# A change to a kernel

A Trainium2 kernel in Tile. Each change is traced through the code before it is run; then its result is given, and at the end why.

## The inputs

The reference program's inputs, by name, type and shape:

~~~text
x: float32 [8, 1024, 512]
cond_1024: float32 [8, 512]
L0_cond_base_layer: float32 [512, 512]
L0_cond_w1: float32 [512, 512]
L0_cond_b1: float32 [512]
L0_cond_w2: float32 [512, 8192]
L0_cond_b2: float32 [8192]
L0_cond_ln_g: float32 [512]
L0_cond_ln_b: float32 [512]
L1_cond_weight: float32 [512, 512]
~~~

## The kernel

This version passes the check below. Lines that stand in the diff are not repeated here, as marked.

~~~python
from contextlib import ExitStack
import concourse.bass as bass
import concourse.tile as tile
from concourse import mybir
from concourse._compat import with_exitstack
F32 = mybir.dt.float32
F32R = mybir.dt.float32r
AF = mybir.ActivationFunctionType
ALU = mybir.AluOpType
AX = mybir.AxisListType
PSUM = bass.MemoryType.PSUM
P = 128
NB = 8
NT = 1024
D = 512
KC = D // P
HT = 512
NHALF = NT // HT
HD = D // 2
LN_EPS = 1e-5
# ... lines 21 to 27 stand in the diff
    nc = tc.nc
    def mm(*args, **kw):
        tc.keep_in_program_order(nc.tensor.matmul(*args, **kw))
# ... lines 31 to 36 stand in the diff
    big = ctx.enter_context(tc.tile_pool(name="big", bufs=9))
    dram = ctx.enter_context(tc.tile_pool(name="dram", bufs=1, space=bass.MemoryType.DRAM))
    acc = ctx.enter_context(tc.tile_pool(name="acc", bufs=4, space=PSUM))
    setup = ctx.enter_context(ExitStack())
    misc = setup.enter_context(tc.tile_pool(name="misc", bufs=2, space=PSUM))
    xps = setup.enter_context(tc.tile_pool(name="xps", bufs=1, space=PSUM))
    sp = setup.enter_context(tc.tile_pool(name="sp", bufs=1))
    def big_tile(name, dtype=F32):
        return big.tile([P, KC, D], dtype, tag="big", name=name)
    w_sb = cp.tile([P, KC, D], F32, name="w_sb")
    b_raw = big_tile("b_raw")
# ... lines 48 to 62 stand in the diff
    neg_a, neg_t, neg_d, neg_u, upper = (cst[:, 2 * P + i:2 * P + i + 1] for i in range(5))
# ... lines 64 to 80 stand in the diff
    bl = cp.tile([P, KC, D], F32R, name="bl")
    wsq = big_tile("wsq")
    ysT = cp.tile([P, KC, NB], F32, name="ysT")
    ysq = sp.tile([P, KC, 4, NB], F32, name="ysq")
    def right_tiles(name):
        h = npool.tile([P, 2, D], F32R, tag="nh", name=f"nh_{name}")
        l = npool.tile([P, 2, D], F32R, tag="nl", name=f"nl_{name}")
        return h, l
# ... lines 89 to 132 stand in the diff
    round_yw(1)
    twice_i(1)
    round_b(1)
# ... lines 136 to 142 stand in the diff
            mm(ps, s[:, k, c * P:(c + 1) * P], m, start=(k == 0 and i == 0),
               stop=(last and k == KC - 1 and i == 2))
    pg = [acc.tile([P, D], F32, tag="acc", name=f"pg_{c}") for c in range(KC)]
    def first_base(k, cs=range(KC)):
        for c in cs:
            base_mms(pg[c], c, k, n0[k], True)
# ... lines 149 to 155 stand in the diff
    class RowsProduct:
        def __init__(self, lhsT, rhs, name):
            pq = misc.tile([P, D], F32, tag="misc", name=f"pq_{name}")
            for j in range(KC):
# ... lines 160 to 166 stand in the diff
            for o in range(KC):
# ... lines 168 to 176 stand in the diff
        turn(pa[:, k, :], ae[:, k * P:(k + 1) * P], ident[:NB, :NB])
    for i, (s, m) in enumerate(((bh, n0[0][0]), (bh, n0[0][1]), (bl, n0[0][0]))):
# ... lines 179 to 225 stand in the diff
    work = ppool.tile([P, KC, D], F32R, tag="pl", name="work")
    turns = [0]
    def work_tile():
# ... lines 229 to 248 stand in the diff
        mm(pd, onesb[:, b, :], dst, start=True, stop=True)
        d_all[b] = pd
    def load_d(b):
        t = npool.tile([P, 2, D], F32, tag="d", name=f"d_{b}", bufs=1)
        for i in range(2):
            d_all[b + i] = t[:, i, :]
            nc.gpsimd.dma_start(t[:, i, :], d_out[b + i:b + i + 1, :].to_broadcast([P, D]))
    def n_half(b, j):
# ... lines 257 to 292 stand in the diff
    crow, b2r = rows[:, 0, :], rows[:, 1:3, :]
# ... lines 294 to 334 stand in the diff
            for i, w in enumerate((wh, wl)):
# ... lines 336 to 379 stand in the diff
                if k == 0:
# ... lines 381 to 417 stand in the diff
            for kk in range(2):
                for i, (a, m) in enumerate(((lh, rh), (lh, rl), (ll, rh))):
                    mm(bank, a[:, kk, at], m[:, kk, :], start=(first and kk == 0 and i == 0),
                       stop=(kk == 1 and i == 2), skip_group_check=not first)
        def unit(self):
            p, s = self.todo.pop(0)
            b, w, z = self.b, ("w", s), ("z", s)
            key = w if p in (1, 6, 7, 4) else z
            first = p in (1, 5, 2)
            if first:
                self.bank[key] = acc.tile([P, D], F32, tag="acc", name=f"pp_{b}_{p}_{s}")
            if (p, s) in ((1, 0), (6, 0)):
                i = b + (p == 6)
                q[i] = big_tile(f"q_{i}")
            bank = self.bank[key]
            self.product(p, s, bank, first)
            c11, c21 = q[b][:, s, :], q[b][:, 2 + s, :]
            c12, c22 = (q[b + 1][:, s, :], q[b + 1][:, 2 + s, :]) if b + 1 in q else (None, None)
# ... lines 436 to 455 stand in the diff
    ph, pl = {}, {}
# ... lines 457 to 543 stand in the diff
    def main(b, t, cuts=((0, D),)):
        s = xs[b, t // 2]
        at = slice((t % 2) * P, (t % 2 + 1) * P)
        for lo, hi in cuts:
            ps = po.tile([P, D], F32, tag="po", name=f"po_{b}_{t}_{lo}")
            for c in range(KC):
                for i, (u, m) in enumerate(((0, ph[b]), (0, pl[b]), (1, ph[b]))):
# ... lines 551 to 557 stand in the diff
    def at(b, t, f, *args):
        after.setdefault((b, t), []).append((f, args))
    def new_pair(b):
        pairs[b] = Pair(b)
    def ranks_22(b):
        for i in range(2):
            rank_p(po, "po", b + 1, 2 + i)
    def ranks_11(b):
# ... lines 566 to 579 stand in the diff
            at(*place(first - 6), load_d, b)
# ... lines 581 to 587 stand in the diff
        at(*place(first + 11), ranks_11, b)
        at(*place(first + 12), ranks_22, b)
        at(*place(first + 13), split_p, b, 0)
        at(*place(first + 13), split_p, b, 1)
        at(*place(first + 17), split_p, b + 1, 0)
        at(*place(first + 19), split_p, b + 1, 1)
    for b in range(NB):
        for t in range(NTT):
            last = b == NB - 1 and t == NTT - 1
            if t == 0 and b + 1 < NB:
                p_tiles(b + 1)
                if b == 0:
                    mask_t(1)
            main(b, t, ((0, D // 2), (D // 2, D)) if last else ((0, D),))
            i = b * NTT + t
            if t % 4 == 0 and i + 4 < NB * NTT:
                load_x(*divmod(i // 4 + 1, NHALF))
            if t % 2 == 0 and i + 4 < NB * NTT:
                split_x(*divmod(i // 2 + 2, NTT // 2))
            for f, args in after.get((b, t), ()):
                f(*args)
def kernel(**inputs):
    import numpy as np
    import concourse.bacc as bacc
    import concourse.tile as tile_
    from concourse.bass_utils import run_bass_kernel_spmd as run
    a = {k: np.asarray(v) for k, v in inputs.items()}
    f32 = np.float32
    def chunks(m):
        return np.ascontiguousarray(m.reshape(KC, P, -1).transpose(1, 0, 2))
    def cols(v):
        return v.reshape(KC, P).T
    cond = a["cond_1024"]
    small = np.concatenate(
        [cols(a["L0_cond_ln_g"]), cols(a["L0_cond_ln_b"]), cols(a["L0_cond_b1"]),
         cond.reshape(NB, KC, P).transpose(2, 1, 0).reshape(P, KC * NB),
         np.eye(P, dtype=f32)], axis=1)
    b2 = a["L0_cond_b2"].reshape(2, D, 4, 2)
    b2rows = np.zeros((4, 4, NB, 2, D), f32)
    b2rows[:, :2] = b2rows[:, 2:] = b2.transpose(2, 3, 0, 1)[:, :, None]
    b2rows = b2rows.reshape(P, 2, D)
    row = np.arange(P)
    rb, rm, rj = row % 8, (row // 8) % 4, row // 32
    rank = 2 * rj + rm % 2
    col = np.arange(P)
    ci, cs, cr = col // 32, (col // 8) % 4, col % 8
    consts = np.zeros((P, 2 * P + 5 + NB + 4), f32)
    for g in range(2):
        consts[:, g * P:(1 + g) * P] = ((rank[:, None] == cr[None])
                                        & (rb[:, None] == 4 * g + ci[None]))
    consts[:, 2 * P] = np.where(cs % 2 == 1, -1.0, 0.0)
    consts[:, 2 * P + 1] = np.where(cs >= 2, -1.0, 0.0)
    consts[:, 2 * P + 2] = np.where(row // 8 == 1, -1.0, 0.0)
    consts[:, 2 * P + 3] = np.where(rm >= 2, -1.0, 0.0)
    consts[:, 2 * P + 4] = rm < 2
    consts[:, 2 * P + 5:2 * P + 5 + NB] = (row[:, None] < 16) & (rb[:, None] == np.arange(NB)[None])
    consts[:, 2 * P + 5 + NB:] = row[:, None] // 32 == np.arange(4)[None]
    arrays = {
        "small": np.ascontiguousarray(small),
        "cond": np.ascontiguousarray(cond),
        "condrows": np.ascontiguousarray(np.broadcast_to(cond, (16, NB, D)).reshape(P, D)),
        "consts": consts,
        "weight": chunks(a["L1_cond_weight"]),
        "w1": chunks(a["L0_cond_w1"]),
        "baseT": chunks(a["L0_cond_base_layer"].T),
        "base": chunks(a["L0_cond_base_layer"]),
        "b2rows": b2rows,
        "w2": np.ascontiguousarray(
            a["L0_cond_w2"].reshape(KC, P, 2, D, 4, 2).transpose(2, 5, 0, 1, 4, 3)),
        "x": np.ascontiguousarray(
            a["x"].reshape(NB, NHALF, HT, KC, P).transpose(0, 1, 4, 3, 2)),
    }
    nc = bacc.Bacc("TRN2", target_bir_lowering=False, num_devices=1)
    args = [nc.dram_tensor(f"in_{n}", v.shape, mybir.dt.from_np(v.dtype), kind="ExternalInput").ap()
            for n, v in arrays.items()]
    o = nc.dram_tensor("out", (NB, NT, D), F32, kind="ExternalOutput").ap()
    with tile_.TileContext(nc) as tc:
        cond_resid_kernel(tc, *args, o)
    r = run(nc, [{f"in_{n}": v for n, v in arrays.items()}], core_ids=[0])
    return r.results[0]["out"]
~~~

## The check

Each version is built for the chip and then run in the instruction-level simulator with its race detector on. The run must end, and the outputs must be finite and agree with the reference within bounds. A version can fail by a data race, a semaphore race, a deadlock, NaN or inf, wrong values, a read of memory that it has not written, or a refusal by the build. The simulator fills memory that was never written with NaN and refuses most reads of bytes that still belong to an earlier tile. Tile gives a tile its slot at its first write; tiles of one tag take their slots in the order in which the code first writes them, while other ready work may be reordered; a deadlock over slots is found when the kernel is built.

## Change 1, to the kernel above

~~~diff
--- before.py
+++ after.py
@@ -21,7 +21,7 @@
 D_EPS = 1e-8
 SCALE = float(1.0 / D ** 0.5)
 NFILL = 4
-WARM = 9
+WARM = 12
 @with_exitstack
 def cond_resid_kernel(ctx: ExitStack, tc: tile.TileContext, small, cond, condrows, consts,
                       weight, w1, baseT, base, b2rows, w2, x, out):
@@ -31,6 +31,14 @@
     def turn(*args):
         tc.keep_in_program_order(nc.tensor.transpose(*args))
     pin = tc.keep_in_program_order
+    class InOrder:
+        on = True
+        def __init__(self, engine):
+            self.engine = engine
+        def __getattr__(self, op):
+            f = getattr(self.engine, op)
+            return lambda *a, **kw: pin(f(*a, **kw)) if InOrder.on else f(*a, **kw)
+    ve, se, sy = InOrder(nc.vector), InOrder(nc.scalar), InOrder(nc.sync)
     cp = ctx.enter_context(tc.tile_pool(name="cp", bufs=1))
     npool = ctx.enter_context(tc.tile_pool(name="npool", bufs=2))
     ppool = ctx.enter_context(tc.tile_pool(name="ppool", bufs=2))
@@ -48,15 +56,14 @@
     sm = cp.tile([P, 44 + P], F32, name="sm")
     scr = big_tile("scr")
     cnd, ae, xab, drow = scr[:NB, 0, :], scr[:NB, 1, :], scr[:, 2, :], scr[:, 3, :]
-    nc.sync.dma_start(sm, small)
-    nc.sync.dma_start(cnd, cond)
-    for k in range(0, KC, 2):
-        nc.sync.dma_start(w_sb[:, k:k + 2, :], weight[:, k:k + 2, :])
-        nc.sync.dma_start(b_raw[:, k:k + 2, :], baseT[:, k:k + 2, :])
+    sy.dma_start(sm, small)
+    sy.dma_start(cnd, cond)
+    for at in (slice(0, 1), slice(1, 2), slice(2, 4)):
+        sy.dma_start(w_sb[:, at, :], weight[:, at, :])
+        sy.dma_start(b_raw[:, at, :], baseT[:, at, :])
     w1_sb = big_tile("w1_sb")
-    nc.sync.dma_start(w1_sb, w1)
+    sy.dma_start(w1_sb, w1)
     cst = cp.tile([P, consts.shape[1]], F32, name="cst")
-    nc.sync.dma_start(cst, consts)
     lng, lnb, b1 = sm[:, 0:4], sm[:, 4:8], sm[:, 8:12]
     condT = sm[:, 12:44].rearrange("p (k b) -> p k b", b=NB)
     ident = sm[:, 44:44 + P]
@@ -64,17 +71,17 @@
     onehot = cst[:, 2 * P + 5:2 * P + 5 + 2]
     mask = cst[:, 2 * P + 5 + NB:2 * P + 5 + NB + 4]
     zero = sp.tile([P, P], mybir.dt.bfloat16, name="zero")
-    nc.vector.memset(zero, 0.0)
+    ve.memset(zero, 0.0)
     warm = misc.tile([P, D], F32, tag="misc", name="warm")
     for _ in range(WARM):
         mm(warm.rearrange("p (a c) -> p a c", c=P), zero,
            zero.unsqueeze(1).to_broadcast([P, D // P, P]), start=True, stop=True)
     eps_d = cp.tile([P, 1], F32, name="eps_d")
-    nc.vector.memset(eps_d, D_EPS)
+    ve.memset(eps_d, D_EPS)
     eps_l = cp.tile([NB, 1], F32, name="eps_l")
-    nc.vector.memset(eps_l, LN_EPS)
+    ve.memset(eps_l, LN_EPS)
     root = cp.tile([NB, 1], F32, name="root")
-    nc.scalar.activation(root, eps_l, AF.Sqrt)
+    se.activation(root, eps_l, AF.Sqrt)
     hT = sp.tile([P, KC, 2, 32], F32, name="hT")
     nc.gpsimd.memset(hT, 0.0)
     bh = cp.tile([P, KC, D], F32R, name="bh")
@@ -89,44 +96,44 @@
     right0 = [right_tiles(f"0_{j}") for j in range(2)]
     n0 = [tuple(t[:, k % 2, :] for t in right0[k // 2]) for k in range(KC)]
     def round_yw(k):
-        pin(nc.scalar.mul(n0[k][0], w_sb[:, k, :], ysT[:, k, 0:1]))
+        se.mul(n0[k][0], w_sb[:, k, :], ysT[:, k, 0:1])
     def rest_yw(k):
         h, l = n0[k]
-        pin(nc.vector.scalar_tensor_tensor(l, w_sb[:, k, :], ysT[:, k, 0:1], h.bitcast(F32),
-                                           ALU.mult, ALU.subtract))
+        ve.scalar_tensor_tensor(l, w_sb[:, k, :], ysT[:, k, 0:1], h.bitcast(F32),
+                                           ALU.mult, ALU.subtract)
     def twice_i(k):
         blk = b_raw[:, k, k * P:(k + 1) * P]
-        pin(nc.vector.scalar_tensor_tensor(blk, ident, 2.0, blk, ALU.mult, ALU.add))
-    def round_b(k, lo=0, hi=D, by=nc.scalar.copy):
-        pin(by(bh[:, k, lo:hi], b_raw[:, k, lo:hi]))
+        ve.scalar_tensor_tensor(blk, ident, 2.0, blk, ALU.mult, ALU.add)
+    def round_b(k, lo=0, hi=D, by=se.copy):
+        (by(bh[:, k, lo:hi], b_raw[:, k, lo:hi]))
     def rest_b(k):
-        pin(nc.vector.tensor_sub(bl[:, k, :], b_raw[:, k, :], bh[:, k, :].bitcast(F32)))
+        ve.tensor_sub(bl[:, k, :], b_raw[:, k, :], bh[:, k, :].bitcast(F32))
     def square_w(k):
-        pin(nc.scalar.activation(wsq[:, k, :], w_sb[:, k, :], AF.Square))
+        se.activation(wsq[:, k, :], w_sb[:, k, :], AF.Square)
     def newton_rsqrt(v, sd, shape, name):
         r = sp.tile(shape, F32, name=f"r_{name}")
-        pin(nc.vector.reciprocal(r, sd))
+        ve.reciprocal(r, sd)
         t = sp.tile(shape, F32, name=f"t_{name}")
-        pin(nc.vector.tensor_mul(t, r, r))
-        pin(nc.vector.tensor_mul(t, t, v))
-        pin(nc.vector.tensor_scalar(t, t, -0.5, 1.5, ALU.mult, ALU.add))
+        ve.tensor_mul(t, r, r)
+        ve.tensor_mul(t, t, v)
+        ve.tensor_scalar(t, t, -0.5, 1.5, ALU.mult, ALU.add)
         return r, t
-    pin(nc.vector.tensor_scalar_mul(ysT, condT, SCALE))
+    ve.tensor_scalar_mul(ysT, condT, SCALE)
     st = sp.tile([NB, 6], F32, name="st")
-    pin(nc.vector.bn_stats(st, cnd))
+    ve.bn_stats(st, cnd)
     mv = sp.tile([NB, 2], F32, name="mv")
-    pin(nc.vector.bn_aggr(mv, st))
+    ve.bn_aggr(mv, st)
     sd = sp.tile([NB, 1], F32, name="sd")
-    pin(nc.scalar.activation(sd, mv[:, 1:2], AF.Sqrt, bias=eps_l))
-    ve = sp.tile([NB, 1], F32, name="ve")
-    pin(nc.vector.tensor_scalar(ve, mv[:, 1:2], 1.0, LN_EPS, ALU.mult, ALU.add))
+    se.activation(sd, mv[:, 1:2], AF.Sqrt, bias=eps_l)
     round_yw(0)
-    r, t = newton_rsqrt(ve, sd, [NB, 1], "l")
+    ve_l = sp.tile([NB, 1], F32, name="ve_l")
+    ve.tensor_scalar(ve_l, mv[:, 1:2], 1.0, LN_EPS, ALU.mult, ALU.add)
+    r, t = newton_rsqrt(ve_l, sd, [NB, 1], "l")
     rstd = sp.tile([NB, 1], F32, name="rstd")
-    pin(nc.vector.tensor_mul(rstd, r, t))
-    pin(nc.vector.tensor_scalar(ae, cnd, mv[:, 0:1], rstd, ALU.subtract, ALU.mult))
+    ve.tensor_mul(rstd, r, t)
+    ve.tensor_scalar(ae, cnd, mv[:, 0:1], rstd, ALU.subtract, ALU.mult)
     twice_i(0)
-    round_b(0, 0, P, nc.vector.tensor_copy)
+    round_b(0, 0, P, ve.tensor_copy)
     round_b(0, P, D)
     rest_yw(0)
     rest_b(0)
@@ -136,7 +143,7 @@
     rest_yw(1)
     rest_b(1)
     ysr = ysT.unsqueeze(2).to_broadcast([P, KC, 4, NB])
-    pin(nc.vector.tensor_mul(ysq, ysr, ysr))
+    ve.tensor_mul(ysq, ysr, ysr)
     def base_mms(ps, c, k, nhl, last):
         h, l = nhl
         for i, (s, m) in enumerate(((bh, h), (bh, l), (bl, h))):
@@ -149,7 +156,7 @@
     q = {0: big_tile("q_0")}
     def keep_first(cs):
         for c in cs:
-            pin(nc.scalar.copy(q[0][:, c, :], pg[c]))
+            se.copy(q[0][:, c, :], pg[c])
     def tmp_tile(name, shape=(P, D), dtype=F32):
         t = npool.tile([P, 2, D], dtype, tag="n", name=name, bufs=4)
         return t[:, 0, :]
@@ -160,7 +167,7 @@
                 mm(pq[32 * j:32 * j + 32, :], lhsT[:, j].rearrange("p m b -> p (m b)"),
                    rhs[:, j, :], start=True, stop=True)
             self.q = tmp_tile(f"q_{name}")
-            pin(nc.scalar.copy(self.q, pq))
+            se.copy(self.q, pq)
             self.name = name
         def turned(self):
             pt = misc.tile([P, KC, P], F32, tag="misc", name=f"pt_{self.name}")
@@ -168,9 +175,9 @@
                 turn(pt[:, o, :], self.q[:, o * P:(o + 1) * P], ident)
             s = sp.tile([P, KC, NB], F32, name=f"s_{self.name}")
             for o in range(KC):
-                pin(nc.vector.tensor_reduce(
+                ve.tensor_reduce(
                     s[:, o, :], pt[:, o, :].rearrange("p (j m b) -> p m b j", j=KC, m=4)[:, 0],
-                    AX.X, ALU.add))
+                    AX.X, ALU.add)
             return s
     pa = misc.tile([P, KC, NB], F32, tag="misc", name="pa")
     for k in range(KC):
@@ -179,47 +186,42 @@
         for c in range(KC):
             mm(pg[c], s[:, 0, c * P:(c + 1) * P], m, start=(i == 0), stop=False)
     aeT = sp.tile([P, KC, 4, NB], F32, name="aeT")
-    pin(nc.vector.tensor_mul(aeT, pa.unsqueeze(2).to_broadcast([P, KC, 4, NB]),
-                             lng.unsqueeze(2).unsqueeze(3).to_broadcast([P, KC, 4, NB])))
-    pin(nc.vector.tensor_add(aeT, aeT,
-                             lnb.unsqueeze(2).unsqueeze(3).to_broadcast([P, KC, 4, NB])))
+    ve.tensor_mul(aeT, pa.unsqueeze(2).to_broadcast([P, KC, 4, NB]),
+                  lng.unsqueeze(2).unsqueeze(3).to_broadcast([P, KC, 4, NB]))
+    ve.tensor_add(aeT, aeT, lnb.unsqueeze(2).unsqueeze(3).to_broadcast([P, KC, 4, NB]))
+    for k in range(KC):
+        square_w(k)
     round_yw(2)
-    for k in range(2):
-        square_w(k)
     twice_i(2)
     round_b(2)
-    for k in range(2, KC):
-        square_w(k)
     rest_yw(2)
     rest_b(2)
+    first_base(1, (0, 1))
+    rv = RowsProduct(ysq, wsq, "v")
+    first_base(1, (2,))
+    rz = RowsProduct(aeT, w1_sb, "z")
+    first_base(1, (3,))
+    v = rv.turned()
+    sv = sp.tile([P, KC, NB], F32, name="sv")
+    se.activation(sv, v, AF.Sqrt, bias=eps_d)
+    se.activation(root, root, AF.Gelu)
+    ve.tensor_scalar(v, v, 1.0, D_EPS, ALU.mult, ALU.add)
+    z = rz.turned()
+    ve.tensor_add(z, z, b1.unsqueeze(2).to_broadcast([P, KC, NB]))
+    for r in range(2):
+        se.activation(
+            hT[:, :, r, :].rearrange("p k (u m b) -> p k u m b", u=2, m=2)[:, :, :, r],
+            z.unsqueeze(2).to_broadcast([P, KC, 2, NB]), AF.Gelu)
+    r, t = newton_rsqrt(v, sv, [P, KC, NB], "d")
+    dT = tmp_tile("dT").rearrange("p (k m b) -> p k m b", k=KC, m=16)
+    ve.tensor_mul(dT, r.unsqueeze(2).to_broadcast([P, KC, 16, NB]),
+                  t.unsqueeze(2).to_broadcast([P, KC, 16, NB]))
     round_yw(3)
     twice_i(3)
     round_b(3)
     rest_yw(3)
     rest_b(3)
-    first_base(1)
-    first_base(2, (0,))
-    rv = RowsProduct(ysq, wsq, "v")
-    first_base(2, (1, 2))
-    v = rv.turned()
-    sv = sp.tile([P, KC, NB], F32, name="sv")
-    pin(nc.scalar.activation(sv, v, AF.Sqrt, bias=eps_d))
-    pin(nc.scalar.activation(root, root, AF.Gelu))
-    pin(nc.vector.tensor_scalar(v, v, 1.0, D_EPS, ALU.mult, ALU.add))
-    r, t = newton_rsqrt(v, sv, [P, KC, NB], "d")
-    dT = tmp_tile("dT").rearrange("p (k m b) -> p k m b", k=KC, m=16)
-    pin(nc.vector.tensor_mul(dT, r.unsqueeze(2).to_broadcast([P, KC, 16, NB]),
-                             t.unsqueeze(2).to_broadcast([P, KC, 16, NB])))
-    rz = RowsProduct(aeT, w1_sb, "z")
-    first_base(2, (3,))
-    first_base(3, (0,))
-    z = rz.turned()
-    pin(nc.vector.tensor_add(z, z, b1.unsqueeze(2).to_broadcast([P, KC, NB])))
-    for r in range(2):
-        pin(nc.scalar.activation(
-            hT[:, :, r, :].rearrange("p k (u m b) -> p k u m b", u=2, m=2)[:, :, :, r],
-            z.unsqueeze(2).to_broadcast([P, KC, 2, NB]), AF.Gelu))
-    first_base(3, (1,))
+    first_base(2, (0, 1, 2))
     pdr = misc.tile([P, D], F32, tag="misc", name="pdr")
     for o in range(KC):
         turn(pdr[:, o * P:(o + 1) * P], dT[:, o].rearrange("p m b -> p (m b)"), ident)
@@ -229,20 +231,13 @@
         turns[0] += 1
         return work[:, turns[0] % KC, :]
     dh = work_tile()
-    pin(nc.scalar.copy(dh, pdr))
-    pin(nc.vector.tensor_copy(drow, pdr))
+    se.copy(dh, pdr)
+    ve.tensor_copy(drow, pdr)
     d_out = dram.tile([NB, D], F32, name="d_out")
     nc.gpsimd.dma_start(d_out, drow[:NB, :])
     dst = sp.tile([P, D], F32R, name="dst")
-    pin(nc.vector.scalar_tensor_tensor(dst, dh.bitcast(F32), neg_d, drow, ALU.mult, ALU.add))
     sel = sp.tile([P, 2, P], F32R, name="sel")
-    nc.gpsimd.tensor_copy(sel, cst[:, 0:2 * P].rearrange("p (g c) -> p g c", g=2))
-    ident2 = sp.tile([P, P], F32, name="ident2")
-    nc.gpsimd.tensor_add(ident2, ident, ident)
     onesb = sp.tile([P, 2, P], F32R, name="onesb")
-    nc.gpsimd.tensor_copy(onesb, onehot.unsqueeze(2).to_broadcast([P, 2, P]))
-    first_base(3, (2, 3))
-    keep_first(range(KC))
     d_all = {}
     def bcast_d(b):
         pd = misc.tile([P, D], F32, tag="misc", name=f"pd_{b}")
@@ -257,36 +252,42 @@
         n = npool.tile([P, 2, D], F32, tag="n", name=f"n_{b}_{j}", bufs=4)
         for kk in range(2):
             k = 2 * j + kk
-            nc.vector.scalar_tensor_tensor(n[:, kk, :], w_sb[:, k, :], ysT[:, k, b:b + 1],
+            ve.scalar_tensor_tensor(n[:, kk, :], w_sb[:, k, :], ysT[:, k, b:b + 1],
                                            d_all[b], ALU.mult, ALU.mult)
             blk = n[:, kk, k * P:(k + 1) * P]
-            nc.vector.tensor_add(blk, blk, ident)
+            ve.tensor_add(blk, blk, ident)
         return n
-    def split_right(n, name, wide=True):
+    def round_right(n, name, wide=True):
         h, l = right_tiles(name)
-        for at in (slice(0, 2),) if wide else (0, 1):
-            nc.scalar.copy(h[:, at, :], n[:, at, :])
-            nc.vector.tensor_sub(l[:, at, :], n[:, at, :], h[:, at, :].bitcast(F32))
-        return h, l
+        ats = (slice(0, 2),) if wide else (0, 1)
+        for at in ats:
+            se.copy(h[:, at, :], n[:, at, :])
+        def rest():
+            for at in ats:
+                ve.tensor_sub(l[:, at, :], n[:, at, :], h[:, at, :].bitcast(F32))
+            return h, l
+        return rest
+    def split_right(n, name):
+        return round_right(n, name)()
     left = {1: (bh[:, 0:2, 0:HD], bl[:, 0:2, 0:HD]),
             2: (bh[:, 2:4, 0:HD], bl[:, 2:4, 0:HD]),
             4: (bh[:, 2:4, HD:D], bl[:, 2:4, HD:D])}
     sraw = {}
     a11, a21 = b_raw[:, 0:2, 0:HD], b_raw[:, 0:2, HD:D]
     a12, a22 = b_raw[:, 2:4, 0:HD], b_raw[:, 2:4, HD:D]
-    def left_sums():
-        s = big_tile("sraw").rearrange("p k (u i) -> p k u i", u=2)
-        s1, s2, s3, s4 = (s[:, i] for i in range(4))
-        nc.vector.tensor_add(s1, a21, a22)
-        nc.vector.tensor_sub(s2, s1, a11)
-        nc.vector.tensor_sub(s4, a12, s2)
-        nc.vector.tensor_sub(s3, a11, a21)
-        for i, s in ((5, s1), (6, s2), (3, s4), (7, s3)):
-            h = cp.tile([P, 2, HD], F32R, name=f"sh_{i}")
-            l = cp.tile([P, 2, HD], F32R, name=f"sl_{i}")
-            nc.scalar.copy(h, s)
-            nc.vector.tensor_sub(l, s, h.bitcast(F32))
-            left[i] = h, l
+    def left_sum(i):
+        if i == 5:
+            sraw["s"] = big_tile("sraw").rearrange("p k (u i) -> p k u i", u=2)
+        s1, s2, s3, s4 = (sraw["s"][:, u] for u in range(4))
+        s, x, y, op = {5: (s1, a21, a22, ve.tensor_add), 6: (s2, s1, a11, ve.tensor_sub),
+                       3: (s4, a12, s2, ve.tensor_sub), 7: (s3, a11, a21, ve.tensor_sub)}[i]
+        op(s, x, y)
+        h = cp.tile([P, 2, HD], F32R, name=f"sh_{i}")
+        l = cp.tile([P, 2, HD], F32R, name=f"sl_{i}")
+        se.copy(h, s)
+        ve.tensor_sub(l, s, h.bitcast(F32))
+        left[i] = h, l
+    b_nat = []
     px = [xps.tile([P, D], F32, name=f"px_{h}") for h in range(2)]
     todo = [(h, r, k) for h in (1, 0) for r in range(2) for k in range(KC)]
     rows = ppool.tile([P, KC, D], F32, tag="ph", name="rows")
@@ -294,41 +295,52 @@
     def w2_group():
         h, r, k = todo.pop(0)
         t = big_tile(f"w2_{h}_{r}_{k}")
-        pin(nc.sync.dma_start(t, w2[h, r, k]))
-        if len(todo) == 12:
-            pin(nc.sync.dma_start(crow, condrows))
-            pin(nc.sync.dma_start(b2r, b2rows))
+        sy.dma_start(t, w2[h, r, k])
+        if len(todo) == 15:
+            sy.dma_start(cst, consts)
+        if len(todo) == 11:
+            sy.dma_start(crow, condrows)
+            sy.dma_start(b2r, b2rows)
+        if len(todo) == 13:
+            b_nat.append(big_tile("b_nat"))
+            sy.dma_start(b_nat[0], base)
         for j in range(4):
             mm(px[h][32 * j:32 * j + 32, :], hT[:, k, r, :], t[:, j, :],
                start=(r == 0 and k == 0), stop=(r == 1 and k == KC - 1))
     def with_bias(h):
-        nc.vector.tensor_add(xab, px[h], b2r[:, h, :])
+        ve.tensor_add(xab, px[h], b2r[:, h, :])
         return xab
     def split(src):
         hi, s = work_tile(), work_tile()
-        nc.scalar.copy(hi, src)
-        nc.vector.scalar_tensor_tensor(s, hi.bitcast(F32), neg_u, src, ALU.mult, ALU.add)
+        se.copy(hi, src)
+        ve.scalar_tensor_tensor(s, hi.bitcast(F32), neg_u, src, ALU.mult, ALU.add)
         return s
     def stack(srcs, neg, name, g):
         ps = misc.tile([P, D], F32, tag="misc", name=f"ps_{name}{g}")
         for i, src in enumerate(srcs):
             mm(ps, sel[:, g, :], src, start=(i == 0), stop=(i == len(srcs) - 1))
         hi = work_tile()
-        nc.scalar.copy(hi, ps)
-        s = cp.tile([P, D], F32R, name=f"st_{name}{g}")
-        nc.vector.scalar_tensor_tensor(s, hi.bitcast(F32), neg, ps, ALU.mult, ALU.add)
-        return s
+        se.copy(hi, ps)
+        def rest():
+            s = cp.tile([P, D], F32R, name=f"st_{name}{g}")
+            ve.scalar_tensor_tensor(s, hi.bitcast(F32), neg, ps, ALU.mult, ALU.add)
+            return s
+        return rest
     def rank_t():
         xb = with_bias(1)
         by = tmp_tile("by")
-        nc.vector.scalar_tensor_tensor(by, crow, SCALE, xb, ALU.mult, ALU.mult)
-        by = split(by).bitcast(F32)
+        ve.scalar_tensor_tensor(by, crow, SCALE, xb, ALU.mult, ALU.mult)
+        hi, s = work_tile(), work_tile()
+        se.copy(hi, by)
+        yield
+        ve.scalar_tensor_tensor(s, hi.bitcast(F32), neg_u, by, ALU.mult, ALU.add)
+        by = s.bitcast(F32)
         yield
         pb = misc.tile([P, KC, P], F32, tag="misc", name="pb")
         for k in range(KC):
             turn(pb[:, k, :], by[:, k * P:(k + 1) * P], ident)
         byT = work_tile().rearrange("p (k c) -> p k c", k=KC)
-        nc.scalar.copy(byT, pb)
+        se.copy(byT, pb)
         yield
         pt = misc.tile([P, D], F32, tag="misc", name="pt_t")
         for k in range(KC):
@@ -336,44 +348,47 @@
                 mm(pt, byT[:, k, :], w[:, k, :], start=(k == 0 and i == 0),
                    stop=(k == KC - 1 and i == 1))
         t = tmp_tile("t")
-        nc.vector.tensor_mul(t, pt, drow)
-        nc.vector.scalar_tensor_tensor(t, xb, upper, t, ALU.mult, ALU.add)
+        ve.tensor_mul(t, pt, drow)
+        ve.scalar_tensor_tensor(t, xb, upper, t, ALU.mult, ALU.add)
         th, tl = work_tile(), work_tile()
-        nc.scalar.copy(th, t)
-        nc.vector.tensor_sub(tl, t, th.bitcast(F32))
+        se.copy(th, t)
         yield
-        stt[0] = stack((th, tl), neg_t, "t", 0)
+        ve.tensor_sub(tl, t, th.bitcast(F32))
         yield
-        stt[1] = stack((th, tl), neg_t, "t", 1)
+        for g in range(2):
+            done = stack((th, tl), neg_t, "t", g)
+            yield
+            stt[g] = done()
+            yield
     def times_d(b, c):
-        nc.vector.tensor_mul(q[b][:, c, :], q[b][:, c, :], d_all[b])
+        ve.tensor_mul(q[b][:, c, :], q[b][:, c, :], d_all[b])
     def twice_i_plus_base():
-        b_nat = big_tile("b_nat")
-        pin(nc.sync.dma_start(b_nat, base))
         for c in range(KC):
-            blk = b_nat[:, c, c * P:(c + 1) * P]
-            nc.vector.tensor_add(blk, blk, ident2)
-        return b_nat
+            blk = b_nat[0][:, c, c * P:(c + 1) * P]
+            ve.scalar_tensor_tensor(blk, ident, 2.0, blk, ALU.mult, ALU.add)
     def add_base(b):
         for c in range(KC):
-            nc.vector.tensor_add(q[b][:, c, :], q[b][:, c, :], b_nat[:, c, :])
-    def split_w():
-        for k in range(KC):
-            nc.scalar.copy(wh[:, k, :], w_sb[:, k, :])
-            nc.vector.tensor_sub(wl[:, k, :], w_sb[:, k, :], wh[:, k, :].bitcast(F32))
+            ve.tensor_add(q[b][:, c, :], q[b][:, c, :], b_nat[0][:, c, :])
+    def round_w(k):
+        se.copy(wh[:, k, :], w_sb[:, k, :])
+    def rest_w(k):
+        ve.tensor_sub(wl[:, k, :], w_sb[:, k, :], wh[:, k, :].bitcast(F32))
     tm = {}
     def mask_t(b):
         g, i = divmod(b, 4)
         tm[b] = npool.tile([P, D], F32R, tag="tm", name=f"tm_{b}", bufs=2)
-        nc.vector.tensor_scalar_mul(tm[b], stt[g].bitcast(F32), mask[:, i:i + 1])
+        ve.tensor_scalar_mul(tm[b], stt[g].bitcast(F32), mask[:, i:i + 1])
     def rank_term(ps, b, c, first):
         mm(ps, sa[b // 4][:, c * P:(c + 1) * P], tm[b], start=first, stop=True,
            skip_group_check=not first)
     class Base:
-        def __init__(self, b, n):
-            self.b, self.n, self.at, self.ps = b, n, 0, {}
-            q[b] = big_tile(f"q_{b}")
+        def __init__(self, b):
+            self.b, self.n, self.at, self.ps = b, [], 0, {}
+        def add(self, hl):
+            self.n += [(hl[0][:, kk, :], hl[1][:, kk, :]) for kk in range(2)]
         def units(self, count):
+            if not self.at:
+                q[self.b] = big_tile(f"q_{self.b}")
             for _ in range(count):
                 j, c, kk = self.at // 8, self.at // 2 % KC, self.at % 2
                 k = 2 * j + kk
@@ -381,37 +396,47 @@
                     self.ps[c] = acc.tile([P, D], F32, tag="acc", name=f"pq_{self.b}_{c}")
                 base_mms(self.ps[c], c, k, self.n[k], True)
                 if k == KC - 1:
-                    nc.scalar.copy(q[self.b][:, c, :], self.ps[c])
+                    se.copy(q[self.b][:, c, :], self.ps[c])
                 self.at += 1
     class Pair:
         ORDER = (1, 2, 5, 6, 3, 7, 4)
         def __init__(self, b):
             self.b = b
             self.todo = [(p, s) for p in self.ORDER for s in range(2)]
-            self.n, self.right, self.bank = {}, {}, {}
-        def prepare(self, p):
+            self.n, self.rest, self.right, self.bank = {}, {}, {}, {}
+        def sums(self, p):
             n, b = self.n, self.b
             if p == 1:
-                r = n["t"] = n_half(b, 0)
-            elif p == 2:
-                r = n["21"] = n_half(b, 1)
-            elif p == 5:
-                n["12"] = n_half(b + 1, 0)
-                r = n["t"]
-                nc.vector.tensor_sub(r, n["12"], r)
+                return n["t"]
+            if p == 2:
+                return n["21"]
+            if p == 3:
+                return n["22"]
+            if p == 5:
+                r, a, c = n["t"], n["12"], n["t"]
             elif p == 6:
-                n["22"] = n_half(b + 1, 1)
-                r = n["t"]
-                nc.vector.tensor_sub(r, n["22"], r)
-            elif p == 3:
-                r = n["22"]
+                r, a, c = n["t"], n["22"], n["t"]
             elif p == 7:
-                r = n["12"]
-                nc.vector.tensor_sub(r, n["22"], r)
+                r, a, c = n["12"], n["22"], n["12"]
             else:
-                r = n["21"]
-                nc.vector.tensor_sub(r, r, n["t"])
-            self.right[p] = split_right(r, f"{b}_p{p}")
+                r, a, c = n["21"], n["21"], n["t"]
+            ve.tensor_sub(r, a, c)
+            return r
+        def make_n(self, p):
+            if p in (1, 2, 5, 6):
+                key, i, j = {1: ("t", 0, 0), 2: ("21", 0, 1), 5: ("12", 1, 0), 6: ("22", 1, 1)}[p]
+                self.n[key] = n_half(self.b + i, j)
+        def round(self, p):
+            self.rest[p] = round_right(self.sums(p), f"{self.b}_p{p}")
+        def finish(self, p):
+            self.right[p] = self.rest[p]()
+        def split_6(self, p):
+            self.round(p)
+            self.finish(p)
+        def prepare(self, p):
+            self.make_n(p)
+            self.round(p)
+            self.finish(p)
         def product(self, p, s, bank, first):
             (lh, ll), (rh, rl) = left[p], self.right[p]
             at = slice(s * P, (s + 1) * P)
@@ -436,20 +461,20 @@
             if p in (3, 4):
                 rank_term(bank, b + (p == 3), s + 2 * (p == 4), False)
             if p == 1:
-                nc.scalar.copy(c11, bank)
+                se.copy(c11, bank)
             elif p == 5:
-                nc.scalar.copy(c21, bank)
+                se.copy(c21, bank)
             elif p == 6:
-                nc.scalar.copy(c12, bank)
+                se.copy(c12, bank)
             elif p == 3:
-                nc.vector.tensor_add(c12, bank, c12)
+                ve.tensor_add(c12, bank, c12)
             elif p == 7:
-                nc.scalar.copy(c22, bank)
-                nc.vector.tensor_add(c22, c22, c21)
+                se.copy(c22, bank)
+                ve.tensor_add(c22, c22, c21)
             elif p == 2:
-                nc.vector.tensor_add(c11, bank, c11)
+                ve.tensor_add(c11, bank, c11)
             else:
-                nc.scalar.copy(c21, bank)
+                se.copy(c21, bank)
         def units(self, count):
             for _ in range(count):
                 self.unit()
@@ -457,87 +482,129 @@
     def p_tiles(b):
         ph[b] = ppool.tile([P, KC, D], F32R, tag="ph", name=f"ph_{b}")
         pl[b] = ppool.tile([P, KC, D], F32R, tag="pl", name=f"pl_{b}")
-    def split_p(b, j):
+    def split_p(b, j, part=None):
         at = slice(2 * j, 2 * j + 2)
-        nc.scalar.copy(ph[b][:, at, :], q[b][:, at, :])
-        nc.vector.tensor_sub(pl[b][:, at, :], q[b][:, at, :], ph[b][:, at, :].bitcast(F32))
+        if part != 1:
+            se.copy(ph[b][:, at, :], q[b][:, at, :])
+        if part != 0:
+            ve.tensor_sub(pl[b][:, at, :], q[b][:, at, :], ph[b][:, at, :].bitcast(F32))
     def rank_p(pool, tag, b, c):
         ps = pool.tile([P, D], F32, tag=tag, name=f"pr_{b}_{c}")
         rank_term(ps, b, c, True)
-        nc.vector.tensor_add(q[b][:, c, :], ps, q[b][:, c, :])
+        ve.tensor_add(q[b][:, c, :], ps, q[b][:, c, :])
     xs = {}
     raw = {}
     def load_x(b, h):
         raw[b, h] = big_tile(f"x_{b}_{h}")
-        pin(nc.sync.dma_start(raw[b, h], x[b, h]))
-    def split_x(b, j):
+        sy.dma_start(raw[b, h], x[b, h])
+    def split_x(b, j, part=None):
         t = raw[b, j // 2][:, :, (j % 2) * 2 * P:(j % 2 + 1) * 2 * P]
-        s = big.tile([P, 2, KC, 2 * P], F32R, tag="big", name=f"xs_{b}_{j}")
-        nc.scalar.copy(s[:, 0], t)
-        nc.vector.tensor_sub(s[:, 1], t, s[:, 0].bitcast(F32))
-        xs[b, j] = s
+        if part != 1:
+            xs[b, j] = big.tile([P, 2, KC, 2 * P], F32R, tag="big", name=f"xs_{b}_{j}")
+            se.copy(xs[b, j][:, 0], t)
+        if part != 0:
+            ve.tensor_sub(xs[b, j][:, 1], t, xs[b, j][:, 0].bitcast(F32))
     stt, sa = [None, None], [None, None]
     wh = ppool.tile([P, KC, D], F32R, tag="ph", name="wh")
     wl = ppool.tile([P, KC, D], F32R, tag="pl", name="wl")
+    for k in range(2):
+        round_w(k)
+    rest_w(0)
+    w2_group()
+    nc.gpsimd.tensor_copy(onesb, onehot.unsqueeze(2).to_broadcast([P, 2, P]))
+    nc.gpsimd.tensor_copy(sel, cst[:, 0:2 * P].rearrange("p (g c) -> p g c", g=2))
+    ve.scalar_tensor_tensor(dst, dh.bitcast(F32), neg_d, drow, ALU.mult, ALU.add)
+    rest_w(1)
+    load_d(2)
+    first_base(2, (3,))
+    first_base(3, (0,))
     w2_group()
     bcast_d(1)
     bcast_d(0)
-    n1 = []
-    def second(j):
-        h, l = split_right(n_half(1, j), f"1_{j}", False)
-        n1.extend((h[:, kk, :], l[:, kk, :]) for kk in range(2))
-    second(0)
-    split_w()
-    load_d(2)
-    for _ in range(4):
-        w2_group()
-    second(1)
-    fill = Base(1, n1)
+    fill = Base(1)
+    n10 = n_half(1, 0)
+    rest10 = round_right(n10, "1_0", False)
+    first_base(3, (1, 2, 3))
+    n11 = n_half(1, 1)
+    rest11 = round_right(n11, "1_1", False)
+    keep_first(range(KC))
+    fill.add(rest10())
+    for k in range(2, KC):
+        round_w(k)
+    for c in range(2):
+        times_d(0, c)
+    fill.add(rest11())
+    for c in range(2, KC):
+        times_d(0, c)
+    w2_group()
+    w2_group()
+    for k in range(2, KC):
+        rest_w(k)
+    twice_i_plus_base()
+    pair = Pair(2)
+    pair.make_n(1)
     for _ in range(3):
         fill.units(2)
         w2_group()
+    pair.round(1)
+    add_base(0)
+    pair.finish(1)
+    fill.units(2)
+    w2_group()
     steps = rank_t()
     next(steps)
-    for c in range(KC):
-        times_d(0, c)
-    b_nat = twice_i_plus_base()
-    for _ in range(2):
-        fill.units(2)
-        w2_group()
-    next(steps)
-    w2_group()
-    next(steps)
-    pair = Pair(2)
-    pair.prepare(1)
+    pair.make_n(2)
+    next(steps)
     fill.units(2)
     w2_group()
-    add_base(0)
-    fill.units(1)
-    w2_group()
+    next(steps)
+    pair.make_n(5)
+    fill.units(2)
+    next(steps)
+    w2_group()
+    next(steps)
+    fill.units(2)
+    w2_group()
+    next(steps)
+    left_sum(5)
     next(steps)
     mask_t(0)
-    fill.units(1)
-    w2_group()
-    for _ in steps:
-        pass
-    w2_group()
+    fill.units(2)
+    w2_group()
+    w2_group()
+    next(steps)
+    pair.round(2)
+    w2_group()
+    next(steps)
+    pair.finish(2)
+    pair.units(1)
+    w2_group()
+    pair.units(1)
     w2_group()
     load_x(0, 0)
     xa = (split(with_bias(0)),)
-    fill.units(2)
-    pair.prepare(2)
-    pair.units(2)
-    sa[0] = stack(xa, neg_a, "a", 0)
-    split_x(0, 0)
+    pair.round(5)
+    pair.units(1)
+    done = stack(xa, neg_a, "a", 0)
+    split_x(0, 0, 0)
+    sa[0] = done()
+    pair.finish(5)
     pair.units(1)
     p_tiles(0)
-    for j in range(2):
-        for i in range(2):
-            rank_p(misc, "misc", 0, 2 * j + i)
-        split_p(0, j)
+    for c in range(KC):
+        rank_p(misc, "misc", 0, c)
+        if c == 1:
+            split_p(0, 0, 0)
+            pair.units(1)
+            split_x(0, 0, 1)
+        if c == 2:
+            split_p(0, 0, 1)
+    split_p(0, 1)
     pair.units(1)
-    sa[1] = stack(xa, neg_a, "a", 1)
+    sa[1] = stack(xa, neg_a, "a", 1)()
     split_x(0, 1)
+    pair.make_n(6)
+    InOrder.on = False
     setup.close()
     po = ctx.enter_context(tc.tile_pool(name="po", bufs=4, space=PSUM))
     opool = ctx.enter_context(tc.tile_pool(name="opool", bufs=4))
@@ -551,7 +618,7 @@
                     mm(ps[:, lo:hi], s[:, u, c, at], m[:, c, lo:hi],
                        start=(c == 0 and i == 0), stop=(c == KC - 1 and i == 2))
             o = opool.tile([P, D], F32, tag="o", name=f"o_{b}_{t}_{lo}")
-            nc.scalar.copy(o[:, lo:hi], ps[:, lo:hi])
+            se.copy(o[:, lo:hi], ps[:, lo:hi])
             nc.scalar.dma_start(out[b, t * P:(t + 1) * P, lo:hi], o[:, lo:hi])
     NTT = NT // P
     after = {}
@@ -566,14 +633,15 @@
         for i in range(2):
             rank_p(po, "po", b, i)
     pairs = {2: pair}
-    at(0, 0, left_sums)
+    for i, p in enumerate((6, 3, 7)):
+        at(0, i, left_sum, p)
     for t in range(4):
         at(0, t + 1, rank_p, po, "po", 1, t)
         if t % 2:
             at(0, t + 1, split_p, 1, t // 2)
     for b in range(2, NB, 2):
         first = (b - 2) * NTT
-        slots = list(range(first + 4, first + 14)) if b == 2 else list(range(first - 1, first + 13))
+        slots = list(range(first + 4, first + 12)) if b == 2 else list(range(first - 1, first + 13))
         place = lambda i: divmod(i, NTT)
         order = [p for p in Pair.ORDER for _ in range(2)][-len(slots):]
         if b > 2:
@@ -581,7 +649,8 @@
             at(*place(first - 4), new_pair, b)
         for n, (i, p) in enumerate(zip(slots, order)):
             if n % 2 == 0:
-                at(*place(i - 2), lambda b=b, p=p: pairs[b].prepare(p))
+                f = "prepare" if (b, p) != (2, 6) else "split_6"
+                at(*place(i - 2), lambda b=b, p=p, f=f: getattr(pairs[b], f)(p))
             at(*place(i), lambda b=b: pairs[b].unit())
         at(*place(first + 5), mask_t, b + 1)
         at(*place(first + 7), mask_t, b)
~~~

### Trace

1. The diff in order.
   - `WARM` 9→12: matmuls into `warm` (tag `misc`).
   - `InOrder` wraps vector, scalar and sync with `pin`.
   - Loads: `w_sb` and `b_raw` come in three slices; `cst` loses its early DMA.
   - The old tile `ve` becomes `ve_l`; the square, round and rest calls move.
   - `first_base`, `rv` and `rz` are reordered (`misc`, tag `n`, `acc`).
   - `ident2` is gone; `sel`, `onesb` and `dst` are written later.
   - `round_right`, `left_sum`, `stack` and `rank_t` are cut into parts (tags `nh`, `nl`, `big`, `misc`, `work`).
   - `Base` and `Pair` are split into parts; `split_p` and `split_x` gain `part`.
   - The driver is reordered, and pair 2 has 8 slots instead of 10.

2. Names. `ve` is now the wrapper, and the variance tile is `ve_l` in both its write and `newton_rsqrt(ve_l, ...)`. `by=se.copy` captures a lambda that reads `InOrder.on` at call time. `left_sum`'s dict holds lambdas and calls only `op(s, x, y)`. Inside `rest`, `at` is local, and `f=f` is bound in the schedule lambda. No name reaches a stale object.

3. Late constants. Is anything in `cst` read before its DMA? The first `w2_group` leaves `len(todo)` at 15 and issues `sy.dma_start(cst, consts)`. The `onesb`, `sel` and `dst` (with `neg_d`) lines follow that call. `neg_u`, `upper`, `neg_t`, `mask` and `neg_a` come later still. `ident` is in `sm`. Each reader follows the writer in the code, so Tile orders it.

4. Count of `w2_group`, 16 needed. One after `rest_w(0)`, one before `bcast_d(1)`, two after `times_d` (4), three in the loop (7), one after `pair.finish(1)` (8). Then 9 after `make_n(2)`, 10 and 11 in the rank steps, 12 and 13 after `mask_t(0)`, 14 after `pair.round(2)`, 15 and 16 around `pair.units(1)`. `todo` puts h=1 in the first 8, and `rank_t` runs `with_bias(1)` after group 8. `with_bias(0)` runs after 16. `crow` and `b2r` load at 11 left, which is group 5, and `b_nat` at 13 left, group 3, before `twice_i_plus_base`.

5. `rank_t` yields: after `hi`, after `s`, after `byT`, after `th`, after `tl`, then two per g, so 9. The driver calls `next` 9 times, hence no StopIteration. `mask_t(0)` follows the seventh, where `stt[0]` is set. `work_tile` indices: `dh` 1, `hi` 2, `s` 3, `byT` 0, `th` 1, `tl` 2, stacks 3 and 0, `split` 1 and 2, stacks 3 and 0. `s` at 3 is turned into `pb` before the first stack writes 3; `th`/`tl` are last read by stack t1, before `split` writes 1 and 2; `xa` at 2 survives to the last stack. No live value is overwritten.

6. `Base`: `fill.units(2)` is called three times in the loop, then five more, 16 units. `n` has four entries after `rest10()` and `rest11()`. `first_base` covers k=1 as (0,1),(2),(3), k=2 as (0,1,2),(3), and k=3 as (0),(1,2,3), before `keep_first`. Each bank gets all its terms.

7. Tags `nh`/`nl`, 2 slots: 0_0, 0_1, 1_0, 1_1, 2_p1, 2_p2, 2_p5. Does `pair.round(1)` wait for ever? 2_p1 needs 1_0 free, but after the loop only units 0 to 5 have run; units 6 and 7 (c=3, k=0,1) read 1_0 and stand after `pair.finish(1)`. So the ScalarE copy waits for later TensorE work. Those matmuls need the h and l of 1_0, bank `ps[3]` (free once `keep_first` copied `pg[3]`) and TensorE's place after group 7. None of them needs a ScalarE or VectorE instruction from `pair.round(1)` onward. The engines have independent streams, as the Trainium skill's architecture page states, so with the order kept per engine the wait resolves. What `keep_in_program_order` links across engines is not printed; an order across all engines would make a cycle here. This stays the main risk.

8. Later `nh` slots: `round(2)` comes after all 16 fill units, so 1_1 is free; `round(5)` comes after both p=1 units. `split_6` at (0,2) follows both p=2 units. Prepare 3, 7 and 4 at (0,4), (0,6), (1,0) follow the p=5, p=6 (at 4, 5) and p=3 (at 6, 7) units. These close in code order.

9. Tag `n`, 4 slots: q_v, q_z, dT, n10, n11, n_t, by, 21, 12, t, 22. At the temporary `t` the live tiles are n_t, 21 and 12; `by` was last read at the second step. At 22 the temporary was last read for `tl`. Exactly four are live, so it fits.

10. Tag `big`, 9 slots: scr, b_raw, w1, wsq, w2 #1, #2, q_0, w2 #3, b_nat fill nine. #4 and #5 take the slots of wsq and w1, both read before group 1; later groups take freed w2 slots. b_nat is free after `add_base(0)`, before q_1 at unit 9. At x_0_0 the long-lived ones are scr, b_raw, q_0, q_1, sraw, q_2, so x_0_0 and xs_0_0 make eight; scr is free after `split`, and xs_0_1 fits. In the main part b_raw and sraw end at (0,2), before q_3 at (0,4). No cycle.

11. `misc`, 2 slots: warm, pa, pq_v, pq_z, pt_v, pt_z, pdr, pd_1, pd_0, pb, pt_t, ps_t0, ps_t1, ps_a0, pr_0.., ps_a1. Each third tile follows the last read of the one two back; for instance ps_a0 follows `stt[0] = done()`, and pd_1's reads end with `n_half(1, 1)` before pb. PSUM stays 4+2+2 banks.

12. `ppool`: pl_0 can take wl's slot, whose last read is `pt`, and ph_0 wh's. pl_1 is written at (0,2), after `work`'s last read in stack a1. These close.

13. Pair 2 runs six units in setup: (1,0),(1,1),(2,0),(2,1),(5,0),(5,1). `slots` is 4..11, eight entries, and `order[-8:]` is 6,6,3,3,7,7,4,4, the remaining eight. `left[5]` exists from `left_sum(5)`; `left[6]`, `left[3]` and `left[7]` from (0,0) to (0,2). p=3 at 6 needs tm[3], written at 5; p=4 at 10 needs tm[2], written at 7. tm[1] is last read at (0,4), so the two `tm` slots suffice. `make_n(6)` supplies `n["22"]` to `split_6`. The rank adds at 11 are registered after the units of that slot.

14. Values: q_0 goes through `keep_first`, `times_d`, `add_base`, `rank_p`, split, the same algebra as before. `scalar_tensor_tensor(blk, ident, 2.0, blk, ...)` equals the old ident2 add. Split halves of ph_0, pl_0 and xs_0_0 are all written before `main(0, 0)`. After `setup.close()` nothing printed reads an `sp` tile.

15. Weighing. Every count and slot order closes, save that step 7 rests on pins being per engine. The riskiest new access is the write of 2_p1 into the slot of 1_0; the `fill.units(2)` after `pair.finish(1)` frees it without needing anything held behind it. The forecast is a pass, with a slot deadlock as the alternative.

Verdict before the run: it passes the check (chance of passing: 80 in 100).

### Result

The version passed the check. It also gave the right result on a Trainium2 chip.

## Why change 1 passed

A near version deadlocked:

~~~text
DeadlockException: Deadlock detected!
Tile d_4_1004 (needed by I-1005, InstDMACopy from kernel.py::250) is waiting for a slot of tag 'd' of pool 'npool' (bufs=1); all of that tag's slots are held by d_2_299.
Tile nh_2_p2_456 (needed by I-458, InstTensorCopy from kernel.py::40) is waiting for a slot of tag 'nh' of pool 'npool' (bufs=2); all of that tag's slots are held by nh_1_1_341, nh_2_p1_426.
If the tiles on a line above must be live at the same time, raise bufs= for their tag or give some of them another tag.
  line 732, in kernel: with tile_.TileContext(nc) as tc:
~~~

From that version to this one:

~~~diff
--- before.py
+++ after.py
@@ -555,10 +555,8 @@
     next(steps)
     pair.make_n(2)
-    pair.round(2)
     next(steps)
     fill.units(2)
     w2_group()
     next(steps)
-    pair.finish(2)
     pair.make_n(5)
     fill.units(2)
@@ -569,25 +567,27 @@
     w2_group()
     next(steps)
-    pair.round(5)
+    left_sum(5)
     next(steps)
     mask_t(0)
-    left_sum(5)
     fill.units(2)
     w2_group()
     w2_group()
     next(steps)
-    w2_group()
-    pair.finish(5)
-    next(steps)
+    pair.round(2)
+    w2_group()
+    next(steps)
+    pair.finish(2)
     pair.units(1)
     w2_group()
+    pair.units(1)
     w2_group()
     load_x(0, 0)
     xa = (split(with_bias(0)),)
-    pair.units(2)
+    pair.round(5)
+    pair.units(1)
     done = stack(xa, neg_a, "a", 0)
     split_x(0, 0, 0)
     sa[0] = done()
-    split_x(0, 0, 1)
+    pair.finish(5)
     pair.units(1)
     p_tiles(0)
@@ -597,4 +597,5 @@
             split_p(0, 0, 0)
             pair.units(1)
+            split_x(0, 0, 1)
         if c == 2:
             split_p(0, 0, 1)
~~~

The tightest place is tag `nh`, with two slots. The tile `nh_2_p2` needs the slot of `nh_1_1`, which the last eight of the 16 `fill` units read.

In this version `pair.round(2)` stands after the last `fill.units(2)`. Those readers are then ahead of it in the code.

In the near version `pair.round(2)` followed `pair.make_n(2)`, when only 8 units stood before it. The message agrees: `nh_2_p2_456` waits, with both slots held by `nh_1_1_341` and `nh_2_p1_426`.

The rest of the cycle is likely, since the message does not print it. The copy in `round` goes through pinned `se`, so `se.copy(byT, pb)` stands behind it on ScalarE. The `pt` matmuls need `byT` and precede units 12 to 15 on TensorE, which must finish with `nh_1_1`. The line for `d_4_1004` is likely a consequence, as `d_2_299` still has readers stuck behind.

`pair.round(1)` also precedes units that free its slot. Units 6 and 7 come next on TensorE after group 7 and need nothing issued after that copy, so the wait ends.

The rule comes from the code and the message: a pinned instruction waiting for a slot must not precede, on its engine, work that the slot's last readers need.

The trace in hindsight. The forecast was right. Step 8 decided it: "`round(2)` comes after all 16 fill units" recounts as 3×2 plus 5×2, and `round(5)` does follow both p=1 units. Step 1 has a false item: "(tags `nh`, `nl`, `big`, `misc`, `work`)"; `work` is a tile of tag `pl`. This affects nothing later. The other counts hold: 16 groups, 9 yields, 8 slots for pair 2.

Step 7 left open how pins act across engines, because that definition is not printed. The pass settles that `pair.round(1)` ahead of units 6 and 7 makes no cycle. Step 7 called that the main risk; the near run shows the same tag failing one tile later, at `nh_2_p2`, which step 8 covered.

To carry over. When the write that takes a tile's slot is moved earlier in a pinned order, list the last readers of the tile holding that slot. Then check that none of them needs work queued behind that write on its engine.
